# A change to a kernel

A Trainium2 kernel in raw Bass. Each change is traced through the code before it is run; then its result is given, and at the end why.

## The inputs

From the reference program:

~~~python
kernel_name = 'mk_dlrm_tower_d1_rec_r8_7b6139'
~~~

The reference program's inputs, by name, type and shape:

~~~text
dense_ctx: float32 [512, 16]
ids: int32 [512, 39]
tbl_0: float32 [12500, 16]
tbl_1: float32 [1250, 16]
tbl_2: float32 [1250, 16]
tbl_3: float32 [1250, 16]
tbl_4: float32 [1250, 16]
tbl_5: float32 [1250, 16]
tbl_6: float32 [125000, 16]
tbl_7: float32 [1000, 16]
tbl_8: float32 [1250, 16]
tbl_9: float32 [12500, 16]
tbl_10: float32 [1250, 16]
tbl_11: float32 [125000, 16]
tbl_12: float32 [1000, 16]
tbl_13: float32 [125000, 16]
tbl_14: float32 [1000, 16]
tbl_15: float32 [12500, 16]
tbl_16: float32 [12500, 16]
tbl_17: float32 [125000, 16]
tbl_18: float32 [1000, 16]
tbl_19: float32 [125000, 16]
tbl_20: float32 [1250, 16]
tbl_21: float32 [1250, 16]
tbl_22: float32 [1000, 16]
tbl_23: float32 [1000, 16]
tbl_24: float32 [125000, 16]
tbl_25: float32 [12500, 16]
tbl_26: float32 [125000, 16]
tbl_27: float32 [12500, 16]
tbl_28: float32 [1250, 16]
tbl_29: float32 [125000, 16]
tbl_30: float32 [1250, 16]
tbl_31: float32 [12500, 16]
tbl_32: float32 [125000, 16]
tbl_33: float32 [1250, 16]
tbl_34: float32 [125000, 16]
tbl_35: float32 [125000, 16]
tbl_36: float32 [1250, 16]
tbl_37: float32 [1000, 16]
tbl_38: float32 [125000, 16]
W_top1: float32 [400, 512]
b_top1: float32 [512]
W_top2: float32 [512, 256]
b_top2: float32 [256]
W_top3: float32 [256, 1]
L0_rec_W0: float32 [128, 1521]
L0_rec_b0: float32 [128]
L0_rec_W1: float32 [128, 4992]
L0_rec_b1: float32 [128]
L0_rec_W2: float32 [128, 4992]
L0_rec_b2: float32 [128]
~~~

## The kernel

This version passes the check below. Parts that the changes do not touch are left out, as marked.

~~~python
from contextlib import ExitStack
import concourse.bass as bass
from concourse import mybir
F32 = mybir.dt.float32
F32R = mybir.dt.float32r
I32 = mybir.dt.int32
U32 = mybir.dt.uint32
ALU = mybir.AluOpType
ACT = mybir.ActivationFunctionType
AX = mybir.AxisListType
P = 128
B, NF, D, H = 512, 39, 16, 128
CH = B // P
SPC = 4
STEPS = CH * SPC
N = B * D // STEPS
BS = N // D
JL, KL = 8, 16
NJ = 5
NK0 = 3
NK1 = H // KL
ROWS_X0 = NK0 * KL
JLAST = NF - (NJ - 1) * JL
GB = P // D
GRP = N // P
NG = NF + 1
L0_TILES = [(0, 0, 0), (1, 0, 0), (0, 1, 1), (1, 1, 1), (2, 1, 0), (3, 1, 0), (4, 0, 1), (4, 1, 1), (4, 2, 0)]
L0_UNITS = [(0, 2), (2, 2), (4, 2), (6, 2), (8, 1)]
SPLIT_J = (0, 2, 3)
L1_UNITS = [(J, K) for half in (0, 4) for K in (half, half + 2) for J in range(NJ)]
HALF = len(L1_UNITS) // 2
UNITS = ([("L1", u) for u in L1_UNITS[:HALF]] + [("L0", u) for u in L0_UNITS] +
         [("L1", u) for u in L1_UNITS[HALF:]])
NU = len(UNITS)
L0_AT = HALF
L0_END = HALF + len(L0_UNITS)
def is_split(i):
    kind, u = UNITS[i]
    return kind == "L1" and u[0] in SPLIT_J
SPLIT_PER_STEP = sum(is_split(i) for i in range(NU))
WHOLE_PER_STEP = NU - SPLIT_PER_STEP
RING_W = 4
RING_S = 3
assert SPC * SPLIT_PER_STEP % RING_S == 0 and SPC * WHOLE_PER_STEP % RING_W == 0
class Step:
    def __init__(self, c, q, has_next=True):
        self.c, self.q, self.has_next = c, q, has_next
        self.static = isinstance(c, int)
    def count(self, per_step, const):
        return self.c * (SPC * per_step) + (per_step * self.q + const)
    def units(self):
        if self.q == -1 and self.static and self.c == 0:
            return list(range(L0_AT, L0_END))
        if not self.has_next:
            return list(range(L0_AT)) + list(range(L0_END, NU))
        return list(range(NU))
    def place(self, i, split):
        before = sum(is_split(u) == split for u in self.units() if u < i)
        if self.q == -1:
            return before, before
        per = SPLIT_PER_STEP if split else WHOLE_PER_STEP
        const = before + sum(is_split(u) == split for u in range(L0_AT, L0_END))
        return self.count(per, const), per * self.q + const
    def done(self, i, split):
        per = SPLIT_PER_STEP if split else WHOLE_PER_STEP
        first = sum(is_split(u) == split for u in range(L0_AT, L0_END))
        upto = sum(is_split(u) == split for u in self.units() if u <= i)
        if self.q == -1:
            return upto
        return self.count(per, first + upto)
def wait(eng, sem, value):
    if isinstance(value, int) and value <= 0:
        return
    eng.wait_ge(sem, value)
def build(nc, dense_ctx, ids, tables, w_top1, b_top1, w_top2, b_top2, w_top3, w0, b0, w1, b1, w2, b2,
          ident_in, mask_in, out):
    ctx = ExitStack()
    with ctx:
        def sb(name, shape, dt=F32):
            return ctx.enter_context(nc.sbuf_tensor(name, shape, dt))
        def ps(name):
            return ctx.enter_context(nc.psum_tensor(name, [P, 512], F32))
        def sem(name):
            return ctx.enter_context(nc.semaphore(name))
        x0_dram = nc.dram_tensor("x0_scratch", [ROWS_X0, B * D], F32).ap()
        x1_dram = nc.dram_tensor("x1_scratch", [STEPS, H, N], F32).ap()
        l1_tiles = [(J, K + m) for (J, K) in L1_UNITS for m in range(2)]
        l1_split = [t for t in l1_tiles if t[0] in SPLIT_J]
        l1_whole = [t for t in l1_tiles if t[0] not in SPLIT_J]
        w1_head = sb("w1_head", [P, len(l1_split), H], F32R)
        w1_tail = sb("w1_tail", [P, len(l1_split), H], F32R)
        w1_whole = sb("w1_whole", [P, len(l1_whole), H])
        w0_tiles = sb("w0_tiles", [P, len(L0_TILES), H])
        w2_tiles = sb("w2_tiles", [P, NF, H])
        ident = sb("ident", [P, P])
        mask = sb("mask", [P, GB])
        bias = sb("bias", [P, 3])
        bias16 = sb("bias16", [P, 1])
        bias_top = sb("bias_top", [P, 6])
        wt3 = sb("wt3", [P, 2])
        dense = sb("dense", [P, CH, 16])
        dense_t = sb("dense_t", [16, B])
        g_sum = sb("g_sum", [P, NG, P])
        raw = g_sum[:, 0:NF, :].rearrange("p a b -> p (a b)")
        rep_j = sb("rep_j", [P, 2, NJ, N])
# ... lines 106 to 123 left out
        z0 = sb("z0", [P, B])
        z1 = sb("z1", [P, B])
        z2 = sb("z2", [P, B])
        wt1 = rep_j[:, 0, 0:4, :]
        wt2 = rep_k[:].rearrange("p a n -> p (a n)")[:, 0:4 * 256].rearrange("p (t m) -> p t m", t=4)
        h1 = rep_x1[:, 0:4, :]
        h2 = rep_x1[:, 4:6, :]
        y_sb = sb("y_sb", [1, B])
        acc1 = [ps("acc1_even"), ps("acc1_odd")]
        acc0 = ps("acc0")
        turn_x2_ps = ps("turn_x2")
        turn_x0 = ps("turn_x0")
        g_ps = [ps("g_even"), ps("g_odd")]
        z2_ps = ps("z2_ps")
        ld_const, ld_w0, ld_w1, ld_w2, ld_top = sem("ld_const"), sem("ld_w0"), sem("ld_w1"), sem("ld_w2"), sem("ld_top")
        ld_dense = sem("ld_dense")
        ld_idx, gathered = sem("ld_idx"), sem("gathered")
        x0_stored, x1_stored = sem("x0_stored"), sem("x1_stored")
        ld_rep_j, ld_rep_k, ld_x1_a, ld_x1_b = sem("ld_rep_j"), sem("ld_rep_k"), sem("ld_x1_a"), sem("ld_x1_b")
        out_stored = sem("out_stored")
        sp_passed, pe_passed, pool_passed = sem("sp_passed"), sem("pe_passed"), sem("pool_passed")
        w0_staged, w0_zeroed, w_turned, w_copied, w_tailed = (sem("w0_staged"), sem("w0_zeroed"), sem("w_turned"),
# ... lines 146 to 148 left out
        full_ready, head_ready, tail_ready, split_used = (sem("full_ready"), sem("head_ready"), sem("tail_ready"),
                                                          sem("split_used"))
        x1_made, x2_made, z0_made = sem("x1_made"), sem("x2_made"), sem("z0_made")
# ... lines 152 to 154 left out
        g_summed, g_made, z1_made, z2_summed, z2_made = (sem("g_summed"), sem("g_made"), sem("z1_made"),
                                                         sem("z2_summed"), sem("z2_made"))
        dense_turned, dense_made = sem("dense_turned"), sem("dense_made")
        h1_summed, h1_made, h2_summed, h2_made, y_summed, y_made = (
            sem("h1_summed"), sem("h1_made"), sem("h2_summed"), sem("h2_made"), sem("y_summed"), sem("y_made"))
        w1_view = raw.rearrange("h (j k) -> h j k", j=NF).rearrange("h j (l g) -> h j l g", g=NK1)
        turns = []
        def w1_source(J, K):
            return w1_view[:, J * JL:min(J * JL + JL, NF), :, K]
# ... lines 164 to 166 left out
        for kind, tiles in (("split", l1_split), ("whole", l1_whole)):
# ... lines 168 to 175 left out
        last_w1_turn = len(turns)
# ... lines 177 to 180 left out
        splits_upto = [sum(t[2] == "split" for t in turns[:g + 1]) for g in range(len(turns))]
        def turn_dst(kind, rows, a, n):
            dst = {"w0": w0_tiles, "split": w1_head, "whole": w1_whole, "w2": w2_tiles}[kind]
            return dst[0:rows, a:a + n, :]
        PE_TURN_X2, PE_G = 5, (9, 16)
        PE_EMB = (3, 8, 13, 18)
        PE_X0P = (9, 13, 17, 21)
        PE_Z2 = 21
        DVE_SUM_X1 = 21
        LAG = 2
        def used(eng, st, i):
            wait(eng, split_used if is_split(i) else whole_used, st.done(i, is_split(i)))
        def k_rows(J):
            return JLAST * KL if J == NJ - 1 else P
        block = ctx.enter_context(nc.Block())
        @block.sync
        def _(sp):
            def settle():
                sp.sem_inc(sp_passed, 1)
            sp.dma_start(ident[:], ident_in).then_inc(ld_const, 16)
            sp.dma_start(mask[:], mask_in).then_inc(ld_const, 16)
            for i, b_ in enumerate((b0, b1, b2)):
                sp.dma_start(bias[:, i:i + 1], b_.rearrange("(p o) -> p o", o=1)).then_inc(ld_const, 16)
            sp.dma_start(w0_raw, w0).then_inc(ld_w0, 16)
            sp.dma_start(raw, w1).then_inc(ld_w1, 16)
            def store_x0(c):
                sp.wait_ge(x0_made, c * 4 + 4)
                settle()
                sp.dma_start(x0_dram[:, bass.ds(c * (P * D), P * D)], x0_sb[0:ROWS_X0, :]).then_inc(x0_stored, 16)
            def load_rep(st, q):
                settle()
                cols = bass.ds(st.count(N, 0), N)
                for J in range(NJ):
                    src = x0_dram[J * JL:(J + 1) * JL, cols].unsqueeze(1).to_broadcast([JL, KL, N])
                    sp.dma_start(rep_j[:, q % 2, J], src).then_inc(ld_rep_j, 16)
                for K in range(NK0):
                    src = x0_dram[K * KL:(K + 1) * KL, cols].unsqueeze(0).to_broadcast([JL, KL, N])
                    sp.dma_start(rep_k[:, K], src).then_inc(ld_rep_k, 16)
            def mults_done(st, i):
                settle()
                wait(sp, whole_ready, st.done(i, False))
                settle()
                if SPLIT_PER_STEP:
                    wait(sp, full_ready, st.done(i, True))
                    settle()
            def load_x1(st, half, semaphore):
                settle()
                src = x1_dram[bass.ds(st.count(1, 0), 1)].rearrange("s (l g) n -> (s l) g n", g=NK1)
                src = src[:, half * 4:half * 4 + 4, :].rearrange("l g n -> l (g n)").unsqueeze(0).to_broadcast([JL, KL, 4 * N])
                sp.dma_start(rep_x1[:, half * 4:half * 4 + 4, :], src).then_inc(semaphore, 16)
            def store_x1(st):
                wait(sp, x1_made, st.count(1, 1))
                settle()
                dst = x1_dram[bass.ds(st.count(1, 0), 1)].rearrange("s k n -> (s k) n")
                sp.dma_start(dst, x1_sb[:]).then_inc(x1_stored, 16)
                wait(sp, x1_stored, st.count(16, 16))
                settle()
            for t in range(2):
                sp.dma_start(wt3[:, t:t + 1], w_top3[t * P:(t + 1) * P]).then_inc(ld_dense, 16)
            for t in range(6):
                b_ = b_top1[t * P:(t + 1) * P] if t < 4 else b_top2[(t - 4) * P:(t - 3) * P]
                sp.dma_start(bias_top[:, t:t + 1], b_.rearrange("(p o) -> p o", o=1)).then_inc(ld_dense, 16)
            sp.dma_start(dense[:], dense_ctx.rearrange("(c p) f -> p c f", p=P)).then_inc(ld_dense, 16)
            sp.wait_ge(w_turned, last_w1_turn)
            sp.dma_start(raw, w2).then_inc(ld_w2, 16)
            store_x0(0)
            sp.wait_ge(x0_stored, 16)
            load_rep(Step(0, 0), 0)
            store_x1(Step(0, 0))
            load_x1(Step(0, 0), 0, ld_x1_a)
            def step(c, q, has_next=True, chunk_after=False):
                st, prev, nxt = Step(c, q, has_next), Step(c, q - 1), Step(c, q + 1)
                mults_done(prev, NU - 1)
                load_x1(st, 1, ld_x1_b)
                if not has_next:
                    sp.dma_start(wt1[:, 0:3, :], w_top1[0:3 * P].rearrange("(t p) m -> p t m", p=P)).then_inc(ld_top, 16)
                    sp.dma_start(wt1[0:16, 3, :], w_top1[3 * P:3 * P + 16]).then_inc(ld_top, 16)
                    sp.dma_start(wt2, w_top2.rearrange("(t p) m -> p t m", p=P)).then_inc(ld_top, 16)
                    return
                if q == 3 and chunk_after:
                    wait(sp, x0_stored, c * 16 + 32)
                load_rep(nxt, q + 1)
                store_x1(nxt)
                mults_done(st, L0_AT - 1)
                load_x1(nxt, 0, ld_x1_a)
                if q == 2 and chunk_after:
                    store_x0(c + 1)
            step(0, 0)
            step(0, 1)
            with sp.Fori(0, CH - 1) as c:
                for q in range(2, 6):
                    step(c, q, chunk_after=True)
            for q in range(2, 4):
                step(CH - 1, q, has_next=q < 3)
            sp.wait_ge(y_made, 1)
            sp.dma_start(out.rearrange("b o -> o b"), y_sb[:]).then_inc(out_stored, 16)
            sp.wait_ge(out_stored, 16)
        @block.gpsimd
        def _(pool):
            nc.gpsimd.memset(x0_sb[:], 0.0).then_inc(x0_zeroed, 1)
            def gather(c):
                if not (isinstance(c, int) and c == 0):
                    pool.wait_ge(gathered, c * (16 * NF))
                pool.dma_start(idx[:], ids[bass.ds(c * P, P), :]).then_inc(ld_idx, 16)
                pool.wait_ge(ld_idx, c * 16 + 16)
                if not (isinstance(c, int) and c == 0):
                    pool.wait_ge(emb_turned, c * 4)
                pool.sem_inc(pool_passed, 1)
                for f in range(NF):
                    pool.indirect_dma_start(
                        out=emb[:, f, :], out_offset=None, in_=tables[f],
                        in_offset=bass.IndirectOffsetOnAxis(ap=idx[:, f:f + 1].bitcast(U32), axis=0)
                    ).then_inc(gathered, 16)
            gather(0)
            with pool.Fori(1, CH) as c:
                gather(c)
        @block.tensor
        def _(pe):
            turned = [0]
            def turn_weights(g):
                srcs, rows, kind, _ = turns[g]
                if g >= len(turn_bank):
                    old = g - len(turn_bank)
                    pe.wait_ge(w_copied, old + 1)
                    wait(pe, w_tailed, splits_upto[old])
                for m, src in enumerate(srcs):
                    mm = pe.transpose(turn_bank[g % len(turn_bank)][0:rows, m * P:(m + 1) * P], src, ident[:])
                mm.then_inc(w_turned, 1)
            def turn_emb(c, part):
                if part == 0:
                    pe.wait_ge(gathered, c * (16 * NF) + 16 * NF)
                    wait(pe, x0p_made, c * 4)
                wait(pe, x0_made, c * 4 + part)
                pe.sem_inc(pe_passed, 1)
                for m in range(4):
                    mm = pe.transpose(turn_x0[0:NF, m * P:(m + 1) * P], emb[:, :, 4 * part + m], ident[:])
                mm.then_inc(emb_turned, 1)
            def turn_x0p(c, part):
                if part == 0:
                    pe.wait_ge(x0_made, c * 4 + 4)
                wait(pe, x0p_made, c * 4 + part)
                for m in range(GRP):
                    g = part * GRP + m
                    mm = pe.transpose(turn_x0[:, m * P:(m + 1) * P], x0_sb[:, g * P:(g + 1) * P], ident[:])
                mm.then_inc(x0_turned, 1)
            def unit(st, i):
                kind, u = UNITS[i]
                split = is_split(i)
                count, at = st.place(i, split)
                slot = at % (RING_S if split else RING_W)
                wait(pe, tail_ready if split else whole_ready, count + 1)
                if kind == "L0":
                    tiles = [(w0_tiles[:, t], P, t == 0, t == len(L0_TILES) - 1) for t in range(u[0], u[0] + u[1])]
                    acc = acc0
                    if i == L0_AT:
                        wait(pe, x1_made, st.count(1, 1))
                else:
                    J, K = u
                    tiles = []
                    for m in range(2):
                        r, first = k_rows(J), i == 0 and m == 0
                        last = i == NU - 1 and m == 1
                        if split:
                            n = l1_split.index((J, K + m))
                            tiles.append(((w1_head[0:r, n], w1_tail[0:r, n]), r, first, last))
                        else:
                            tiles.append((w1_whole[0:r, l1_whole.index((J, K + m))], r, first, last))
                    acc = acc1[st.q % 2]
                    if i == 0:
                        wait(pe, x2_made, st.count(1, -1))
                for m, (w, r, first, last) in enumerate(tiles):
                    if split:
                        head, tail = z_head[0:r, slot, m], z_tail[0:r, slot, m]
                        pe.matmul(acc[:], w[0], head, start=first, stop=False)
                        pe.matmul(acc[:], w[0], tail, start=False, stop=False)
                        mm = pe.matmul(acc[:], w[1], head, start=False, stop=last)
                    else:
                        mm = pe.matmul(acc[:], w, z_whole[0:r, slot, m], start=first, stop=last)
                mm.then_inc(split_used if split else whole_used, 1)
            def turn_x2(st):
                wait(pe, x2_made, st.count(1, 1))
                wait(pe, x2p_made, st.count(1, 0))
                for g in range(GRP):
                    mm = pe.transpose(turn_x2_ps[:, g * P:(g + 1) * P], x2_sb[:, g * P:(g + 1) * P], ident[:])
                mm.then_inc(x2_turned, 1)
            def g_products(st, groups):
                if groups[0] == 0:
                    wait(pe, x2p_made, st.count(1, 1))
                    wait(pe, blk_made, st.count(1, 1))
                for g in groups:
                    if g >= 2:
                        pe.wait_ge(g_made, st.count(GRP, g - 1))
                    pe.matmul(g_ps[g % 2][:, 0:NG * GB], x2_p[:, g], x0_blk[:, g].rearrange("p j b -> p (j b)"),
                              start=True, stop=True).then_inc(g_summed, 1)
            def l2_product(c):
                wait(pe, g_made, c * (GRP * SPC) + GRP * SPC)
                for j in range(NF):
                    mm = pe.matmul(z2_ps[:, 0:P], w2_tiles[:, j], g_sum[:, j, :], start=j == 0, stop=j == NF - 1)
                mm.then_inc(z2_summed, 1)
            def step(c, q, has_next=True, chunk_next=None):
                st, prev = Step(c, q, has_next), Step(c, q - 1)
                for i in st.units():
                    if not (st.static and c * SPC + q == 0):
                        if i == PE_TURN_X2:
                            turn_x2(prev)
                        if i in PE_G:
                            g_products(prev, (0, 1) if i == PE_G[0] else (2, 3))
                    if q == 2 and chunk_next is not None and i in PE_EMB:
                        turn_emb(chunk_next, PE_EMB.index(i))
                    if q == 4 and i in PE_X0P:
                        turn_x0p(chunk_next, PE_X0P.index(i))
                    if q == 4 and i == PE_Z2:
                        l2_product(c)
                    unit(st, i)
            pe.wait_ge(ld_const, 16 * 5)
            pe.wait_ge(w0_staged, len(L0_TILES))
            for g in range(last_w1_turn):
                if turns[g][2] != "w0":
                    pe.wait_ge(ld_w1, 16)
                turn_weights(g)
            for part in range(4):
                turn_emb(0, part)
            for part in range(SPC):
                turn_x0p(0, part)
            pe.wait_ge(ld_dense, 16 * 9)
            for m in range(CH):
                mm = pe.transpose(acc0[0:16, m * P:(m + 1) * P], dense[:, m], ident[:])
            mm.then_inc(dense_turned, 1)
            pe.wait_ge(ld_w2, 16)
            for g in range(last_w1_turn, len(turns)):
                turn_weights(g)
            pe.wait_ge(dense_made, 1)
            pe.wait_ge(w_copied, len(turns))
            wait(pe, w_tailed, splits_upto[-1])
            first = Step(0, -1)
            for i in first.units():
                unit(first, i)
            step(0, 0)
            step(0, 1)
            with pe.Fori(0, CH - 1) as c:
                for q in range(2, 6):
                    step(c, q, chunk_next=c + 1)
            for q in range(2, 4):
                step(CH - 1, q, has_next=q < 3)
            last = Step(CH - 1, 3, False)
            turn_x2(last)
            g_products(last, (0, 1))
            g_products(last, (2, 3))
            l2_product(CH - 1)
            pe.wait_ge(ld_top, 16 * 3)
            pe.wait_ge(z1_made, CH)
            pe.wait_ge(z0_made, STEPS)
            banks = [acc1[0], acc1[1], acc0, turn_x2_ps]
            for m in range(4):
                cols = slice(m * P, (m + 1) * P)
                pe.matmul(banks[m][:], wt1[0:16, 3, cols], dense_t[:], start=True, stop=False)
                pe.matmul(banks[m][:], wt1[:, 0, cols], z0[:], start=False, stop=False)
                pe.matmul(banks[m][:], wt1[:, 1, cols], z1[:], start=False, stop=False)
            pe.wait_ge(z2_made, CH)
            for m in range(4):
                cols = slice(m * P, (m + 1) * P)
                pe.matmul(banks[m][:], wt1[:, 2, cols], z2[:], start=False, stop=True).then_inc(h1_summed, 1)
            for t in range(4):
                pe.wait_ge(h1_made, t + 1)
                for m in range(2):
                    mm = pe.matmul(g_ps[m][:], wt2[:, t, m * P:(m + 1) * P], h1[:, t], start=t == 0, stop=t == 3)
                    if t == 3:
                        mm.then_inc(h2_summed, 1)
            for t in range(2):
                pe.wait_ge(h2_made, t + 1)
                mm = pe.matmul(turn_x0[0:1, :], wt3[:, t:t + 1], h2[:, t], start=t == 0, stop=t == 1)
            mm.then_inc(y_summed, 1)
        @block.vector
        def _(dve):
            nc.vector.memset(w0_sym, 0.0).then_inc(w0_zeroed, 1)
            dve.wait_ge(w0_zeroed, 1)
            dve.wait_ge(ld_w0, 16)
            w0_jk = w0_raw.rearrange("h (j k) -> h j k", j=NF)
            for t, (J, K, both) in enumerate(L0_TILES):
# ... lines 460 to 480 left out
            def operands(st, i):
                kind, u = UNITS[i]
                if kind == "L0":
                    slot = (st.q + 1) % 2
                    tiles = L0_TILES[u[0]:u[0] + u[1]]
                    J, K = tiles[0][0], tiles[0][1]
                    if len(tiles) == 1:
                        return rep_j[:, slot, J:J + 1], rep_k[:, K:K + 1]
                    if tiles[1][0] > J:
                        return rep_j[:, slot, J:J + 2], rep_k[:, K:K + 1].to_broadcast([P, 2, N])
                    return rep_j[:, slot, J:J + 1].to_broadcast([P, 2, N]), rep_k[:, K:K + 2]
                J, K = u
                return rep_j[:, st.q % 2, J:J + 1].to_broadcast([P, 2, N]), rep_x1[:, K:K + 2]
            def tail(st, i):
                count, at = st.place(i, True)
                slot = at % RING_S
                dve.wait_ge(head_ready, count + 1)
                wait(dve, split_used, count + (1 - RING_S))
                nc.vector.tensor_tensor(z_tail[:, slot], z_full[:, slot],
                                        z_head[:, slot].bitcast(F32), ALU.subtract).then_inc(tail_ready, 1)
            def product(st, i):
                split = is_split(i)
                count, at = st.place(i, split)
                slot = at % (RING_S if split else RING_W)
                if i == L0_AT:
                    dve.wait_ge(ld_rep_j, st.count(16 * NJ, 32 * NJ))
                    dve.wait_ge(ld_rep_k, st.count(16 * NK0, 32 * NK0))
                if i == 0:
                    dve.wait_ge(ld_x1_a, st.count(16, 16))
                if i == L0_END:
                    dve.wait_ge(ld_x1_b, st.count(16, 16))
                in0, in1 = operands(st, i)
                tiles = in0.shape[1]
                if split:
                    wait(dve, tail_ready, count + (1 - RING_S))
                    nc.vector.tensor_tensor(z_full[:, slot], in0, in1, ALU.mult).then_inc(full_ready, 1)
                else:
                    wait(dve, whole_used, count + (1 - RING_W))
                    nc.vector.tensor_tensor(z_whole[:, slot, 0:tiles], in0, in1, ALU.mult).then_inc(whole_ready, 1)
            def sum_x1(st):
                dve.wait_ge(x1_made, st.count(1, 1))
                nc.vector.tensor_reduce(z0[:, bass.ds(st.count(BS, 0), BS)], x1_sb[:].rearrange("p (b d) -> p b d", d=D),
                                        AX.X, ALU.add).then_inc(z0_made, 1)
            def step(c, q, has_next=True):
                st = Step(c, q, has_next)
                late = None
                for i in st.units():
                    product(st, i)
                    if late is not None:
                        tail(st, late)
                    late = i if is_split(i) else None
                    if i == DVE_SUM_X1 and has_next and q >= 0:
                        sum_x1(Step(c, q + 1))
            dve.wait_ge(w_turned, sum(t[2] == "w0" for t in turns))
            step(0, -1)
            sum_x1(Step(0, 0))
            step(0, 0)
            step(0, 1)
            with dve.Fori(0, CH - 1) as c:
# ... lines 540 to 544 left out
        def _(act):
            act.wait_ge(ld_const, 16 * 5)
            def copy_turned(g):
                srcs, rows, kind, a = turns[g]
                act.wait_ge(w_turned, g + 1)
                m = len(srcs)
                nc.scalar.activation(turn_dst(kind, rows, a, m),
                                     turn_bank[g % len(turn_bank)][0:rows, 0:m * P].rearrange("p (t h) -> p t h", t=m),
                                     ACT.Copy).then_inc(w_copied, 1)
            def copy_emb(c, part):
                if part == 0:
                    wait(act, x0_stored, c * 16)
                    wait(act, x0_turned, c * SPC)
                act.wait_ge(emb_turned, c * 4 + (part + 1))
                dst = x0_sb[0:NF, :].rearrange("j (b d) -> j b d", d=D)[:, :, 4 * part:4 * part + 4]
                nc.scalar.activation(dst.rearrange("j b m -> j m b"),
                                     turn_x0[0:NF, :].rearrange("j (m b) -> j m b", m=4), ACT.Copy).then_inc(x0_made, 1)
            def copy_x0p(c, part):
                act.wait_ge(x0_turned, c * SPC + (part + 1))
                nc.scalar.activation(x0_p[:, part * GRP:(part + 1) * GRP, :],
                                     turn_x0[:].rearrange("p (g j) -> p g j", g=GRP)[:, :, 0:NF],
                                     ACT.Copy).then_inc(x0p_made, 1)
            def make_x1(st):
                used(act, Step(st.c, st.q - 1), L0_END - 1)
                wait(act, x1_stored, st.count(16, 0))
                wait(act, z0_made, st.count(1, 0))
                nc.scalar.activation(x1_sb[:], acc0[:], ACT.Identity, bias=bias[:, 0:1]).then_inc(x1_made, 1)
            def make_x2(st):
                used(act, st, NU - 1)
                wait(act, x2_turned, st.count(1, 0))
                nc.scalar.activation(x2_sb[:], acc1[st.q % 2][:], ACT.Identity, bias=bias[:, 1:2]).then_inc(x2_made, 1)
            def make_blk(st):
                wait(act, g_summed, st.count(GRP, 0))
                part = st.q % SPC
                act.wait_ge(x0p_made, st.count(1, SPC - part))
                for b_ in range(GB):
                    ins = nc.scalar.activation(x0_blk[:, :, 0:NF, b_], x0_p[:, part * GRP:(part + 1) * GRP, :], ACT.Copy,
                                               scale=mask[:, b_:b_ + 1])
                ins.then_inc(blk_made, 1)
            def make_x2p(st):
                act.wait_ge(x2_turned, st.count(1, 1))
                wait(act, g_summed, st.count(GRP, 0))
                nc.scalar.activation(x2_p[:], turn_x2_ps[:].rearrange("p (g h) -> p g h", g=GRP),
                                     ACT.Copy).then_inc(x2p_made, 1)
            def copy_g(st, groups):
                if st.q % SPC == 0 and groups[0] == 0:
                    wait(act, z2_summed, st.c + st.q // SPC)
                for g in groups:
                    act.wait_ge(g_summed, st.count(GRP, g + 1))
                    b_ = (st.q % SPC) * BS + g * GB
                    nc.scalar.activation(g_sum[:, :, b_:b_ + GB],
                                         g_ps[g % 2][:, 0:NG * GB].rearrange("p (j b) -> p j b", b=GB),
                                         ACT.Copy).then_inc(g_made, 1)
            def make_z1(c):
                act.wait_ge(g_made, c * (SPC * GRP) + SPC * GRP)
                nc.scalar.activation(z1[:, bass.ds(c * P, P)], g_sum[:, NF, :], ACT.Copy).then_inc(z1_made, 1)
            def make_z2(c):
                act.wait_ge(z2_summed, c + 1)
                nc.scalar.activation(z2[:, bass.ds(c * P, P)], z2_ps[:, 0:P], ACT.Identity,
                                     bias=bias16[:]).then_inc(z2_made, 1)
            def head(st, i):
                count, at = st.place(i, True)
                slot = at % RING_S
                act.wait_ge(full_ready, count + 1)
                wait(act, split_used, count + (1 - RING_S))
                nc.scalar.activation(z_head[:, slot], z_full[:, slot], ACT.Copy).then_inc(head_ready, 1)
            def step(c, q, has_next=True, chunk_next=None):
                st, prev = Step(c, q, has_next), Step(c, q - 1)
                first = st.static and c * SPC + q == 0
                for i in st.units():
                    if is_split(i):
                        head(st, i)
                    if not first:
                        if i == 2:
                            make_x2(prev)
                        if i == 3:
                            make_blk(prev)
                        if i == PE_TURN_X2 + LAG:
                            make_x2p(prev)
                        if i == PE_G[0] + LAG or (not has_next and i == L0_END):
                            copy_g(prev, (0, 1))
                        if i == PE_G[1] + LAG:
                            copy_g(prev, (2, 3))
                    if q == 2 and chunk_next is not None and i - LAG in PE_EMB:
                        copy_emb(chunk_next, PE_EMB.index(i - LAG))
                    if q == 4 and i - LAG in PE_X0P:
                        copy_x0p(chunk_next, PE_X0P.index(i - LAG))
                    if i == L0_END + LAG and has_next:
                        make_x1(Step(c, q + 1))
                    if q == 4 and i == PE_G[1] + LAG + 1:
                        make_z1(c)
                    if q == 4 and i == PE_Z2 + LAG:
                        make_z2(c)
            for g in range(last_w1_turn):
                copy_turned(g)
            act.wait_ge(x0_zeroed, 1)
            for part in range(4):
                copy_emb(0, part)
            for part in range(SPC):
                copy_x0p(0, part)
            act.wait_ge(dense_turned, 1)
            nc.scalar.activation(dense_t[:], acc0[0:16, :], ACT.Copy).then_inc(dense_made, 1)
            for g in range(last_w1_turn, len(turns)):
                copy_turned(g)
            make_x1(Step(0, 0))
            act.wait_ge(blk_ones, GRP)
            act.wait_ge(b2_scaled, 1)
            step(0, 0)
            step(0, 1)
# ... lines 654 to 663 left out
            copy_g(last, (2, 3))
            make_z1(CH - 1)
            make_z2(CH - 1)
            banks = [acc1[0], acc1[1], acc0, turn_x2_ps]
            for t in range(4):
                act.wait_ge(h1_summed, t + 1)
                nc.scalar.activation(h1[:, t], banks[t][:], ACT.Relu, bias=bias_top[:, t:t + 1]).then_inc(h1_made, 1)
            for t in range(2):
                act.wait_ge(h2_summed, t + 1)
                nc.scalar.activation(h2[:, t], g_ps[t][:], ACT.Relu, bias=bias_top[:, 4 + t:5 + t]).then_inc(h2_made, 1)
            act.wait_ge(y_summed, 1)
            nc.scalar.activation(y_sb[:], turn_x0[0:1, :], ACT.Copy).then_inc(y_made, 1)
def kernel(**inputs):
    import numpy as _np
    import concourse.bacc as _bacc
# ... lines 679 to 682 left out
    def take(name, a):
        a = _np.ascontiguousarray(a)
        arrays[f"in_{name}"] = a
        return nc.dram_tensor(f"in_{name}", a.shape, _mybir.dt.from_np(a.dtype), kind="ExternalInput").ap()
    ap = {name: take(name, a) for name, a in inputs.items()}
    ident = take("ident", _np.eye(128, dtype=_np.float32))
    mask = take("mask", _np.repeat(_np.eye(8, dtype=_np.float32), 16, axis=0))
    out = nc.dram_tensor("out", (512, 1), _mybir.dt.float32, kind="ExternalOutput").ap()
# ... lines 691 to 696 left out
~~~

## The check

Each version is built for the chip and then run in the instruction-level simulator with its race detector on. The run must end, and the outputs must be finite and agree with the reference within bounds. A version can fail by a data race, a semaphore race, a deadlock, NaN or inf, wrong values, a read of memory that it has not written, or a refusal by the build. The simulator fills memory that was never written with NaN and refuses most reads of bytes that still belong to an earlier tile.

## Change 1, to the kernel above

~~~diff
--- before.py
+++ after.py
@@ -26,18 +26,21 @@
 NG = NF + 1
 L0_TILES = [(0, 0, 0), (1, 0, 0), (0, 1, 1), (1, 1, 1), (2, 1, 0), (3, 1, 0), (4, 0, 1), (4, 1, 1), (4, 2, 0)]
 L0_UNITS = [(0, 2), (2, 2), (4, 2), (6, 2), (8, 1)]
-SPLIT_J = (0, 2, 3)
-L1_UNITS = [(J, K) for half in (0, 4) for K in (half, half + 2) for J in range(NJ)]
-HALF = len(L1_UNITS) // 2
-UNITS = ([("L1", u) for u in L1_UNITS[:HALF]] + [("L0", u) for u in L0_UNITS] +
-         [("L1", u) for u in L1_UNITS[HALF:]])
+A_UNITS = [(J, K) for K in (0, 2) for J in range(NJ)]
+B_UNITS = [(J, K) for K in (4, 6) for J in range(NJ)]
+UNITS = ([("A", u) for u in A_UNITS] + [("B", u) for u in B_UNITS])
+L0_FIRST = 7
+for n_, u_ in enumerate(L0_UNITS):
+    UNITS.insert(L0_FIRST + 2 * n_, ("L0", u_))
 NU = len(UNITS)
-L0_AT = HALF
-L0_END = HALF + len(L0_UNITS)
+L0_ALL = [i for i, (kind, _) in enumerate(UNITS) if kind == "L0"]
+L0_LAST = L0_ALL[-1]
+A_LAST = max(i for i, (kind, _) in enumerate(UNITS) if kind == "A")
+B_FIRST = min(i for i, (kind, _) in enumerate(UNITS) if kind == "B")
+SPLIT = [i for i in range(0, NU - 1, 2) if i not in L0_ALL]
 def is_split(i):
-    kind, u = UNITS[i]
-    return kind == "L1" and u[0] in SPLIT_J
-SPLIT_PER_STEP = sum(is_split(i) for i in range(NU))
+    return i in SPLIT
+SPLIT_PER_STEP = len(SPLIT)
 WHOLE_PER_STEP = NU - SPLIT_PER_STEP
 RING_W = 4
 RING_S = 3
@@ -49,25 +52,25 @@
     def count(self, per_step, const):
         return self.c * (SPC * per_step) + (per_step * self.q + const)
     def units(self):
-        if self.q == -1 and self.static and self.c == 0:
-            return list(range(L0_AT, L0_END))
+        if self.q == -1:
+            return L0_ALL
+        rest = [i for i in range(NU) if i not in L0_ALL]
         if not self.has_next:
-            return list(range(L0_AT)) + list(range(L0_END, NU))
+            return rest
+        if self.static and self.c * SPC + self.q == 0:
+            return L0_ALL + rest
         return list(range(NU))
-    def place(self, i, split):
-        before = sum(is_split(u) == split for u in self.units() if u < i)
+    def place(self, i, split, through=0):
+        order = self.units()
+        upto = order if i is None else order[:order.index(i) + through]
+        before = sum(is_split(u) == split for u in upto)
         if self.q == -1:
             return before, before
         per = SPLIT_PER_STEP if split else WHOLE_PER_STEP
-        const = before + sum(is_split(u) == split for u in range(L0_AT, L0_END))
+        const = before + sum(is_split(u) == split for u in L0_ALL)
         return self.count(per, const), per * self.q + const
     def done(self, i, split):
-        per = SPLIT_PER_STEP if split else WHOLE_PER_STEP
-        first = sum(is_split(u) == split for u in range(L0_AT, L0_END))
-        upto = sum(is_split(u) == split for u in self.units() if u <= i)
-        if self.q == -1:
-            return upto
-        return self.count(per, first + upto)
+        return self.place(i, split, 1)[0]
 def wait(eng, sem, value):
     if isinstance(value, int) and value <= 0:
         return
@@ -84,9 +87,10 @@
             return ctx.enter_context(nc.semaphore(name))
         x0_dram = nc.dram_tensor("x0_scratch", [ROWS_X0, B * D], F32).ap()
         x1_dram = nc.dram_tensor("x1_scratch", [STEPS, H, N], F32).ap()
-        l1_tiles = [(J, K + m) for (J, K) in L1_UNITS for m in range(2)]
-        l1_split = [t for t in l1_tiles if t[0] in SPLIT_J]
-        l1_whole = [t for t in l1_tiles if t[0] not in SPLIT_J]
+        l1_split, l1_whole = ([(u[0], u[1] + m) for i, (kind, u) in enumerate(UNITS) if kind != "L0"
+                               and is_split(i) == split for m in range(2)] for split in (True, False))
+        l1_split.sort(key=lambda t: t[0] == NJ - 1)
+        l1_whole.sort(key=lambda t: t[0] == NJ - 1)
         w1_head = sb("w1_head", [P, len(l1_split), H], F32R)
         w1_tail = sb("w1_tail", [P, len(l1_split), H], F32R)
         w1_whole = sb("w1_whole", [P, len(l1_whole), H])
@@ -135,11 +139,13 @@
         turn_x0 = ps("turn_x0")
         g_ps = [ps("g_even"), ps("g_odd")]
         z2_ps = ps("z2_ps")
+        h1_ps = [acc1[0], acc0, turn_x0, acc1[1]]
         ld_const, ld_w0, ld_w1, ld_w2, ld_top = sem("ld_const"), sem("ld_w0"), sem("ld_w1"), sem("ld_w2"), sem("ld_top")
         ld_dense = sem("ld_dense")
         ld_idx, gathered = sem("ld_idx"), sem("gathered")
         x0_stored, x1_stored = sem("x0_stored"), sem("x1_stored")
-        ld_rep_j, ld_rep_k, ld_x1_a, ld_x1_b = sem("ld_rep_j"), sem("ld_rep_k"), sem("ld_x1_a"), sem("ld_x1_b")
+        ld_rep_j = [sem("ld_rep_j_even"), sem("ld_rep_j_odd")]
+        ld_rep_k, ld_x1_a, ld_x1_b = sem("ld_rep_k"), sem("ld_x1_a"), sem("ld_x1_b")
         out_stored = sem("out_stored")
         sp_passed, pe_passed, pool_passed = sem("sp_passed"), sem("pe_passed"), sem("pool_passed")
         w0_staged, w0_zeroed, w_turned, w_copied, w_tailed = (sem("w0_staged"), sem("w0_zeroed"), sem("w_turned"),
@@ -186,7 +192,7 @@
         PE_EMB = (3, 8, 13, 18)
         PE_X0P = (9, 13, 17, 21)
         PE_Z2 = 21
-        DVE_SUM_X1 = 21
+        DVE_LAG = 5
         LAG = 2
         def used(eng, st, i):
             wait(eng, split_used if is_split(i) else whole_used, st.done(i, is_split(i)))
@@ -207,12 +213,15 @@
                 sp.wait_ge(x0_made, c * 4 + 4)
                 settle()
                 sp.dma_start(x0_dram[:, bass.ds(c * (P * D), P * D)], x0_sb[0:ROWS_X0, :]).then_inc(x0_stored, 16)
-            def load_rep(st, q):
+            def load_rep_j(st):
                 settle()
                 cols = bass.ds(st.count(N, 0), N)
                 for J in range(NJ):
                     src = x0_dram[J * JL:(J + 1) * JL, cols].unsqueeze(1).to_broadcast([JL, KL, N])
-                    sp.dma_start(rep_j[:, q % 2, J], src).then_inc(ld_rep_j, 16)
+                    sp.dma_start(rep_j[:, st.q % 2, J], src).then_inc(ld_rep_j[st.q % 2], 16)
+            def load_rep_k(st):
+                settle()
+                cols = bass.ds(st.count(N, 0), N)
                 for K in range(NK0):
                     src = x0_dram[K * KL:(K + 1) * KL, cols].unsqueeze(0).to_broadcast([JL, KL, N])
                     sp.dma_start(rep_k[:, K], src).then_inc(ld_rep_k, 16)
@@ -220,9 +229,8 @@
                 settle()
                 wait(sp, whole_ready, st.done(i, False))
                 settle()
-                if SPLIT_PER_STEP:
-                    wait(sp, full_ready, st.done(i, True))
-                    settle()
+                wait(sp, full_ready, st.done(i, True))
+                settle()
             def load_x1(st, half, semaphore):
                 settle()
                 src = x1_dram[bass.ds(st.count(1, 0), 1)].rearrange("s (l g) n -> (s l) g n", g=NK1)
@@ -245,12 +253,20 @@
             sp.dma_start(raw, w2).then_inc(ld_w2, 16)
             store_x0(0)
             sp.wait_ge(x0_stored, 16)
-            load_rep(Step(0, 0), 0)
+            load_rep_j(Step(0, 0))
+            load_rep_k(Step(0, 0))
+            load_rep_j(Step(0, 1))
+            mults_done(Step(0, -1), None)
+            load_rep_k(Step(0, 1))
             store_x1(Step(0, 0))
             load_x1(Step(0, 0), 0, ld_x1_a)
+            load_x1(Step(0, 0), 1, ld_x1_b)
+            store_x1(Step(0, 1))
+            mults_done(Step(0, 0), A_LAST)
+            load_x1(Step(0, 1), 0, ld_x1_a)
             def step(c, q, has_next=True, chunk_after=False):
                 st, prev, nxt = Step(c, q, has_next), Step(c, q - 1), Step(c, q + 1)
-                mults_done(prev, NU - 1)
+                mults_done(prev, None)
                 load_x1(st, 1, ld_x1_b)
                 if not has_next:
                     sp.dma_start(wt1[:, 0:3, :], w_top1[0:3 * P].rearrange("(t p) m -> p t m", p=P)).then_inc(ld_top, 16)
@@ -259,13 +275,13 @@
                     return
                 if q == 3 and chunk_after:
                     wait(sp, x0_stored, c * 16 + 32)
-                load_rep(nxt, q + 1)
+                load_rep_j(nxt)
+                load_rep_k(nxt)
                 store_x1(nxt)
-                mults_done(st, L0_AT - 1)
+                mults_done(st, A_LAST)
                 load_x1(nxt, 0, ld_x1_a)
                 if q == 2 and chunk_after:
                     store_x0(c + 1)
-            step(0, 0)
             step(0, 1)
             with sp.Fori(0, CH - 1) as c:
                 for q in range(2, 6):
@@ -332,7 +348,7 @@
                 if kind == "L0":
                     tiles = [(w0_tiles[:, t], P, t == 0, t == len(L0_TILES) - 1) for t in range(u[0], u[0] + u[1])]
                     acc = acc0
-                    if i == L0_AT:
+                    if i == L0_FIRST:
                         wait(pe, x1_made, st.count(1, 1))
                 else:
                     J, K = u
@@ -379,17 +395,17 @@
                 mm.then_inc(z2_summed, 1)
             def step(c, q, has_next=True, chunk_next=None):
                 st, prev = Step(c, q, has_next), Step(c, q - 1)
-                for i in st.units():
+                for n, i in enumerate(st.units()):
                     if not (st.static and c * SPC + q == 0):
-                        if i == PE_TURN_X2:
+                        if n == PE_TURN_X2:
                             turn_x2(prev)
-                        if i in PE_G:
-                            g_products(prev, (0, 1) if i == PE_G[0] else (2, 3))
-                    if q == 2 and chunk_next is not None and i in PE_EMB:
-                        turn_emb(chunk_next, PE_EMB.index(i))
-                    if q == 4 and i in PE_X0P:
-                        turn_x0p(chunk_next, PE_X0P.index(i))
-                    if q == 4 and i == PE_Z2:
+                        if n in PE_G:
+                            g_products(prev, (0, 1) if n == PE_G[0] else (2, 3))
+                    if q == 2 and chunk_next is not None and n in PE_EMB:
+                        turn_emb(chunk_next, PE_EMB.index(n))
+                    if q == 4 and n in PE_X0P:
+                        turn_x0p(chunk_next, PE_X0P.index(n))
+                    if q == 4 and n == PE_Z2:
                         l2_product(c)
                     unit(st, i)
             pe.wait_ge(ld_const, 16 * 5)
@@ -398,23 +414,22 @@
                 if turns[g][2] != "w0":
                     pe.wait_ge(ld_w1, 16)
                 turn_weights(g)
-            for part in range(4):
-                turn_emb(0, part)
-            for part in range(SPC):
-                turn_x0p(0, part)
-            pe.wait_ge(ld_dense, 16 * 9)
-            for m in range(CH):
-                mm = pe.transpose(acc0[0:16, m * P:(m + 1) * P], dense[:, m], ident[:])
-            mm.then_inc(dense_turned, 1)
             pe.wait_ge(ld_w2, 16)
             for g in range(last_w1_turn, len(turns)):
                 turn_weights(g)
-            pe.wait_ge(dense_made, 1)
+            pe.wait_ge(ld_dense, 16 * 9)
             pe.wait_ge(w_copied, len(turns))
             wait(pe, w_tailed, splits_upto[-1])
+            for m in range(CH):
+                mm = pe.transpose(z2_ps[0:16, m * P:(m + 1) * P], dense[:, m], ident[:])
+            mm.then_inc(dense_turned, 1)
+            for part in range(4):
+                turn_emb(0, part)
             first = Step(0, -1)
             for i in first.units():
                 unit(first, i)
+            for part in range(SPC):
+                turn_x0p(0, part)
             step(0, 0)
             step(0, 1)
             with pe.Fori(0, CH - 1) as c:
@@ -423,23 +438,31 @@
             for q in range(2, 4):
                 step(CH - 1, q, has_next=q < 3)
             last = Step(CH - 1, 3, False)
+            def top1(m, t, **flags):
+                rhs = (z0[:], z1[:], z2[:], dense_t[:])[t]
+                w = wt1[0:16, 3, m * P:(m + 1) * P] if t == 3 else wt1[:, t, m * P:(m + 1) * P]
+                return pe.matmul(h1_ps[m][:], w, rhs, **{"start": False, "stop": False, **flags})
+            pe.wait_ge(ld_top, 16 * 3)
+            pe.wait_ge(z0_made, STEPS)
+            pe.wait_ge(dense_made, 1)
+            top1(0, 3, start=True)
+            top1(0, 0)
             turn_x2(last)
+            top1(1, 3, start=True)
+            top1(1, 0)
             g_products(last, (0, 1))
+            top1(2, 3, start=True)
+            top1(2, 0)
             g_products(last, (2, 3))
+            top1(3, 3, start=True)
+            top1(3, 0)
+            pe.wait_ge(z1_made, CH)
+            for m in range(4):
+                top1(m, 1)
             l2_product(CH - 1)
-            pe.wait_ge(ld_top, 16 * 3)
-            pe.wait_ge(z1_made, CH)
-            pe.wait_ge(z0_made, STEPS)
-            banks = [acc1[0], acc1[1], acc0, turn_x2_ps]
-            for m in range(4):
-                cols = slice(m * P, (m + 1) * P)
-                pe.matmul(banks[m][:], wt1[0:16, 3, cols], dense_t[:], start=True, stop=False)
-                pe.matmul(banks[m][:], wt1[:, 0, cols], z0[:], start=False, stop=False)
-                pe.matmul(banks[m][:], wt1[:, 1, cols], z1[:], start=False, stop=False)
             pe.wait_ge(z2_made, CH)
             for m in range(4):
-                cols = slice(m * P, (m + 1) * P)
-                pe.matmul(banks[m][:], wt1[:, 2, cols], z2[:], start=False, stop=True).then_inc(h1_summed, 1)
+                top1(m, 2, stop=True).then_inc(h1_summed, 1)
             for t in range(4):
                 pe.wait_ge(h1_made, t + 1)
                 for m in range(2):
@@ -448,7 +471,7 @@
                         mm.then_inc(h2_summed, 1)
             for t in range(2):
                 pe.wait_ge(h2_made, t + 1)
-                mm = pe.matmul(turn_x0[0:1, :], wt3[:, t:t + 1], h2[:, t], start=t == 0, stop=t == 1)
+                mm = pe.matmul(turn_x2_ps[0:1, :], wt3[:, t:t + 1], h2[:, t], start=t == 0, stop=t == 1)
             mm.then_inc(y_summed, 1)
         @block.vector
         def _(dve):
@@ -502,12 +525,13 @@
                 split = is_split(i)
                 count, at = st.place(i, split)
                 slot = at % (RING_S if split else RING_W)
-                if i == L0_AT:
-                    dve.wait_ge(ld_rep_j, st.count(16 * NJ, 32 * NJ))
+                if i == L0_FIRST:
+                    nq = st.q + 1
+                    dve.wait_ge(ld_rep_j[nq % 2], st.c * (16 * NJ * SPC // 2) + 16 * NJ * (nq // 2 + 1))
                     dve.wait_ge(ld_rep_k, st.count(16 * NK0, 32 * NK0))
                 if i == 0:
                     dve.wait_ge(ld_x1_a, st.count(16, 16))
-                if i == L0_END:
+                if i == B_FIRST:
                     dve.wait_ge(ld_x1_b, st.count(16, 16))
                 in0, in1 = operands(st, i)
                 tiles = in0.shape[1]
@@ -524,16 +548,18 @@
             def step(c, q, has_next=True):
                 st = Step(c, q, has_next)
                 late = None
-                for i in st.units():
+                order = st.units()
+                for n, i in enumerate(order):
                     product(st, i)
                     if late is not None:
                         tail(st, late)
                     late = i if is_split(i) else None
-                    if i == DVE_SUM_X1 and has_next and q >= 0:
+                    if st.static and c * SPC + q == 0 and n == order.index(L0_LAST):
+                        sum_x1(st)
+                    if has_next and q >= 0 and n == order.index(L0_LAST) + DVE_LAG:
                         sum_x1(Step(c, q + 1))
             dve.wait_ge(w_turned, sum(t[2] == "w0" for t in turns))
             step(0, -1)
-            sum_x1(Step(0, 0))
             step(0, 0)
             step(0, 1)
             with dve.Fori(0, CH - 1) as c:
@@ -565,7 +591,7 @@
                                      turn_x0[:].rearrange("p (g j) -> p g j", g=GRP)[:, :, 0:NF],
                                      ACT.Copy).then_inc(x0p_made, 1)
             def make_x1(st):
-                used(act, Step(st.c, st.q - 1), L0_END - 1)
+                used(act, Step(st.c, st.q - 1), L0_LAST)
                 wait(act, x1_stored, st.count(16, 0))
                 wait(act, z0_made, st.count(1, 0))
                 nc.scalar.activation(x1_sb[:], acc0[:], ACT.Identity, bias=bias[:, 0:1]).then_inc(x1_made, 1)
@@ -611,42 +637,41 @@
             def step(c, q, has_next=True, chunk_next=None):
                 st, prev = Step(c, q, has_next), Step(c, q - 1)
                 first = st.static and c * SPC + q == 0
-                for i in st.units():
+                order = st.units()
+                for n, i in enumerate(order):
                     if is_split(i):
                         head(st, i)
                     if not first:
-                        if i == 2:
+                        if n == 2:
                             make_x2(prev)
-                        if i == 3:
+                        if n == 3:
                             make_blk(prev)
-                        if i == PE_TURN_X2 + LAG:
+                        if n == PE_TURN_X2 + LAG:
                             make_x2p(prev)
-                        if i == PE_G[0] + LAG or (not has_next and i == L0_END):
+                        if n == PE_G[0] + LAG:
                             copy_g(prev, (0, 1))
-                        if i == PE_G[1] + LAG:
+                        if n == PE_G[1] + LAG:
                             copy_g(prev, (2, 3))
-                    if q == 2 and chunk_next is not None and i - LAG in PE_EMB:
-                        copy_emb(chunk_next, PE_EMB.index(i - LAG))
-                    if q == 4 and i - LAG in PE_X0P:
-                        copy_x0p(chunk_next, PE_X0P.index(i - LAG))
-                    if i == L0_END + LAG and has_next:
+                    if q == 2 and chunk_next is not None and n - LAG in PE_EMB:
+                        copy_emb(chunk_next, PE_EMB.index(n - LAG))
+                    if q == 4 and n - LAG in PE_X0P:
+                        copy_x0p(chunk_next, PE_X0P.index(n - LAG))
+                    if has_next and n == order.index(L0_LAST) + LAG:
                         make_x1(Step(c, q + 1))
-                    if q == 4 and i == PE_G[1] + LAG + 1:
+                    if q == 4 and n == PE_G[1] + LAG + 1:
                         make_z1(c)
-                    if q == 4 and i == PE_Z2 + LAG:
+                    if q == 4 and n == PE_Z2 + LAG:
                         make_z2(c)
-            for g in range(last_w1_turn):
+            for g in range(len(turns)):
                 copy_turned(g)
+            act.wait_ge(dense_turned, 1)
+            nc.scalar.activation(dense_t[:], z2_ps[0:16, :], ACT.Copy).then_inc(dense_made, 1)
             act.wait_ge(x0_zeroed, 1)
             for part in range(4):
                 copy_emb(0, part)
+            make_x1(Step(0, 0))
             for part in range(SPC):
                 copy_x0p(0, part)
-            act.wait_ge(dense_turned, 1)
-            nc.scalar.activation(dense_t[:], acc0[0:16, :], ACT.Copy).then_inc(dense_made, 1)
-            for g in range(last_w1_turn, len(turns)):
-                copy_turned(g)
-            make_x1(Step(0, 0))
             act.wait_ge(blk_ones, GRP)
             act.wait_ge(b2_scaled, 1)
             step(0, 0)
@@ -664,15 +689,14 @@
             copy_g(last, (2, 3))
             make_z1(CH - 1)
             make_z2(CH - 1)
-            banks = [acc1[0], acc1[1], acc0, turn_x2_ps]
             for t in range(4):
                 act.wait_ge(h1_summed, t + 1)
-                nc.scalar.activation(h1[:, t], banks[t][:], ACT.Relu, bias=bias_top[:, t:t + 1]).then_inc(h1_made, 1)
+                nc.scalar.activation(h1[:, t], h1_ps[t][:], ACT.Relu, bias=bias_top[:, t:t + 1]).then_inc(h1_made, 1)
             for t in range(2):
                 act.wait_ge(h2_summed, t + 1)
                 nc.scalar.activation(h2[:, t], g_ps[t][:], ACT.Relu, bias=bias_top[:, 4 + t:5 + t]).then_inc(h2_made, 1)
             act.wait_ge(y_summed, 1)
-            nc.scalar.activation(y_sb[:], turn_x0[0:1, :], ACT.Copy).then_inc(y_made, 1)
+            nc.scalar.activation(y_sb[:], turn_x2_ps[0:1, :], ACT.Copy).then_inc(y_made, 1)
 def kernel(**inputs):
     import numpy as _np
     import concourse.bacc as _bacc
~~~

### Trace

1. Hunks in order.
 - Unit tables: `UNITS` becomes A and B units with L0 interleaved, and `SPLIT` is chosen by index.
 - `Step.units/place/done` count through a list order.
 - `l1_split`/`l1_whole` are rebuilt and sorted.
 - `h1_ps` is new, and `ld_rep_j` becomes an even/odd pair.
 - SP: `load_rep` is split in two; the prologue loads step 1 early.
 - PE: hooks go by position `n`; dense moves to `z2_ps`; w2 turns come earlier; the tail uses `top1`, with y in `turn_x2_ps`.
 - DVE: new rep waits, `B_FIRST`, and moved `sum_x1`.
 - ACT: hooks by `n`; the prologue is reordered.

2. Tables. Inserting at 7, 9, 11, 13, 15 gives A at 0-6, 8, 10, 12, L0 at 7, 9, 11, 13, 15, and B at 14, 16-24. `NU` = 25, `A_LAST` = 12, `B_FIRST` = 14, `L0_LAST` = 15. `SPLIT` is the even indices 0..22, 12 of them, leaving 13 whole. Both were 12 and 13 before, so 48 % 3 = 0 and 52 % 4 = 0 hold. Split tiles are 24 and whole tiles 16, so the weight buffers keep their sizes.

3. Weights. Units 4 and 12 are J = 4 and now split, with 112 rows. The sort puts 20 full-row tiles before 4 short ones, and 12 before 4. PE slices `w1_head[0:r, n]`, `w1_tail[0:r, n]` and `z_head[0:r, slot, m]`, so rows 112-127 are not read there. The lines that group turns and write `w1_tail` are left out; `turns` carries `rows` and `turn_dst` uses `dst[0:rows, ...]`. Nothing printed contradicts a row-correct tail.

4. Counts. Does `place` agree with emission in the three orders? Step -1 gives 5 whole. Step (0,0) runs `L0_ALL + rest`: its L0 units count 5+0..5+4, and `done(L0_LAST)` is 10. `done(12)` there is 5+5+3 = 13 whole and 7 split, matching the emitted products. A middle step: whole units through 15 are 1,3,5,7,9,11,13,15, eight, so 13q+13. The last step: 8 whole plus 5 gives 13·15+13 = 208 = 5+195+8. All agree, and the slots continue modulo 4 and 3.

5. Accumulation. Every order starts its L1 units with 0 and ends with 24, so `start=first` and `stop=last` bracket acc1. L0 interleaves into `acc0`, another bank. The Trainium skill's PSUM page says `first_mm` clears bits only in its own bank and quadrants, so the interleaving is harmless. `i == L0_FIRST` waits `x1_made` ≥ q+1 before restarting `acc0`, which is after ACT read it.

6. SP prologue. rep_j[0], rep_k(0), rep_j[1] load after `x0_stored` 16. Could overwriting rep_k race with step -1? `mults_done(Step(0, -1), None)` waits `whole_ready` 5, all five readers. Its split value is 0 and is skipped. Then `ld_rep_k` reaches 96, which is what DVE asks at q = 0 (`st.count(48, 96)`).

7. Semaphore `ld_rep_j`. Step 0's and step 1's loads can be in flight together. With one semaphore, increments could mix; the DMA page warns of exactly this sharing. The pair prevents it: DVE waits `ld_rep_j[0]` ≥ 80, then `[1]` ≥ 80, then `[0]` ≥ 160. At register c, nq = 6: 160c+320, and loads so far are (2c+4)·80. Equal. The next load to a parity follows `mults_done(prev, None)`, hence follows the earlier wait.

8. rep_x1. A reads K 0..3, B reads 4..7. Half 0 for step q+1 loads after `mults_done(st, A_LAST)`; half 1 for step q after all of q-1. In the prologue, halves a and b of step 0 load after `store_x1(Step(0, 0))`, and step 1's half a after 13 whole and 7 split products. Safe.

9. Startup cycle. ACT copies all turns, dense, emb, then `make_x1(Step(0,0))`, then x0p. PE runs turns, dense, emb, the five L0 units, then `turn_x0p`. Does `make_x1` wait on something behind x0p? It needs `whole_used` 5, supplied before `turn_x0p`. w2 needs `ld_w2`, issued by SP after `last_w1_turn` turns and before `store_x0(0)`. No loop. DVE in step (0,0): the fifth L0 product needs `whole_used` 6, so PE's first L0 of step 0, which needs `x1_made` 1 and x0p turns; ACT supplies both without needing DVE's later work. `sum_x1(st)` comes at n = 4, before ACT's `make_x1(Step(0, 1))` at n = 6, which needs `z0_made` 1 and `x1_stored` 16. SP stores step 0 before it awaits `x1_made` 2. It flows.

10. Ring with consecutive splits. In step (0,0) and the last step, 6, 8, 10, 12, 14, 16 are adjacent splits, and `tail` lags by one. Product k waits `tail_ready` ≥ k-2, that is tail k-3, while tails through k-2 are already issued. Head k waits `split_used` ≥ k-2, whose unit k-3 needs only that tail. No stall. Unit 24 is whole, so no tail is dropped at the end.

11. Middle-step hooks. ACT n = 2 makes x2, PE n = 5 turns it, ACT n = 7 copies; PE n = 9 products, ACT n = 11 copies; PE n = 16, ACT n = 18. `make_x1` at ACT n = 17 needs PE unit 15, which precedes PE's n = 16 hook. DVE's `sum_x1` at n = 20 needs that `make_x1`, which with the `head` of unit 16 before it needs products through 16. Emb at 3/8/13/18 against 5/10/15/20, x0p at 9..21 against 11..23, z2 at 21 against 23: each producer comes first. The last step has 20 entries, so n = 18 still exists and the old special case is not needed.

12. Dense in `z2_ps`. The transposes follow `w_copied` ≥ `len(turns)` and the `w_tailed` wait, so a turning bank there would be free. `l2_product(0)` writes it only after `g_made` 16, set by later ACT work; ScalarE is strict FIFO by the skill. PE waits `dense_made` before reading `dense_t`.

13. Tail banks. `top1(0)` writes acc1[0], last read by `make_x2(step 14)`; `turn_x2(prev)` in step 15 already waited for it. acc0: `z0_made` 16 follows `x1_made` 16. turn_x0: its last ACT read was in chunk 3's x0p copy, earlier than the waited `x2_made`. acc1[1]: `top1(3)` follows `turn_x2(last)`, which waits the last `x2_made`. `turn_x2_ps` for y follows `x2p_made` through `g_products(last)`. wt1 lands in rep_j slot 0, last read in step 14, after `mults_done(prev, None)`; step 15 uses slot 1. `z1_made` 4 needs only g copies, so placing it before `l2_product` makes no cycle. `z2` closes each group with `stop=True`.

14. Weighing. The riskiest new access is the early overwrite of rep_k and the second rep_j load, closed by `mults_done(Step(0, -1), None)` and the semaphore pair. Residual doubt sits in the unseen weight-tail lines for 112-row split tiles and any unseen use of removed names. The printed lines yield no fault; the forecast is a pass.

Verdict before the run: it passes the check (chance of passing: 86 in 100).

### Result

The version passed the check.

## Why change 1 passed

A near version failed with a semaphore race:

~~~text
SemaphoreRace: DVE (I-2521) waits for semaphore $110 ld_rep_j >= 80, which can be met by SP (I-75) (incremented it to 16), SP (I-76) (incremented it to 32), SP (I-77) (incremented it to 48), SP (I-78) (incremented it to 64), SP (I-79) (incremented it to 80) and also by SP (I-78) (incremented it to 64), SP (I-79) (incremented it to 80), SP (I-85) (incremented it to 96), SP (I-86) (incremented it to 112), SP (I-87) (incremented it to 128): on hardware the wait may pass after either.
~~~

From that version to this one:

~~~diff
--- before.py
+++ after.py
@@ -145,5 +145,6 @@
         ld_idx, gathered = sem("ld_idx"), sem("gathered")
         x0_stored, x1_stored = sem("x0_stored"), sem("x1_stored")
-        ld_rep_j, ld_rep_k, ld_x1_a, ld_x1_b = sem("ld_rep_j"), sem("ld_rep_k"), sem("ld_x1_a"), sem("ld_x1_b")
+        ld_rep_j = [sem("ld_rep_j_even"), sem("ld_rep_j_odd")]
+        ld_rep_k, ld_x1_a, ld_x1_b = sem("ld_rep_k"), sem("ld_x1_a"), sem("ld_x1_b")
         out_stored = sem("out_stored")
         sp_passed, pe_passed, pool_passed = sem("sp_passed"), sem("pe_passed"), sem("pool_passed")
@@ -218,5 +219,5 @@
                 for J in range(NJ):
                     src = x0_dram[J * JL:(J + 1) * JL, cols].unsqueeze(1).to_broadcast([JL, KL, N])
-                    sp.dma_start(rep_j[:, st.q % 2, J], src).then_inc(ld_rep_j, 16)
+                    sp.dma_start(rep_j[:, st.q % 2, J], src).then_inc(ld_rep_j[st.q % 2], 16)
             def load_rep_k(st):
                 settle()
@@ -526,5 +527,6 @@
                 slot = at % (RING_S if split else RING_W)
                 if i == L0_FIRST:
-                    dve.wait_ge(ld_rep_j, st.count(16 * NJ, 32 * NJ))
+                    nq = st.q + 1
+                    dve.wait_ge(ld_rep_j[nq % 2], st.c * (16 * NJ * SPC // 2) + 16 * NJ * (nq // 2 + 1))
                     dve.wait_ge(ld_rep_k, st.count(16 * NK0, 32 * NK0))
                 if i == 0:
@@ -553,7 +555,7 @@
                         tail(st, late)
                     late = i if is_split(i) else None
+                    if st.static and c * SPC + q == 0 and n == order.index(L0_LAST):
+                        sum_x1(st)
                     if has_next and q >= 0 and n == order.index(L0_LAST) + DVE_LAG:
-                        if st.static and c * SPC + q == 0:
-                            sum_x1(st)
                         sum_x1(Step(c, q + 1))
             dve.wait_ge(w_turned, sum(t[2] == "w0" for t in turns))
~~~

The easiest place to break is the SP prologue. `load_rep_j(Step(0, 1))` is now issued before any `mults_done`, so ten rep_j loads can be in flight when DVE makes its first rep wait.

In the near version all ten raised one `ld_rep_j`. The message shows the wait `>= 80` being met by I-75 to I-79, likely step 0's five loads. It could also be met by I-78, I-79, I-85, I-86 and I-87, the last three likely step 1's. That sum is also 80 while I-75 to I-77 are still out, so DVE could multiply tiles that have not landed.

The rule is in the message and on the Trainium skill's DMA page: two DMAs in flight must not share a semaphore whose count stands for one of them.

Here `.then_inc(ld_rep_j[st.q % 2], 16)` separates the two groups, and DVE waits on `ld_rep_j[nq % 2]` for `16 * NJ * (nq // 2 + 1)`: 80, 80, 160. The next load of a parity follows `mults_done(prev, None)`, so its earlier wait has passed.

The kernel before the change was safe with one semaphore, because its step 1 load came after `mults_done(prev, NU - 1)`. `ld_rep_k` stays single because `mults_done(Step(0, -1), None)` still precedes its second load.

The trace in hindsight. The forecast was right. Step 9 covered the other lines of the repair, which move `sum_x1(st)` to n = 4: by the printed code, at n = 9 it would sit behind a `tail` whose `head` ACT issues only after `make_x1(Step(0, 1))`, which waits for that sum. Step 7 decided the fault in the message: it named two loads in flight, the mixing under one semaphore, and the parity pair, and its counts recount correctly (160c+320 against (2c+4)·80). Step 6 gave the matching reason for `ld_rep_k`.

Step 3 rested on the left-out lines that group turns and write `w1_tail`, and step 12 on the left-out `turn_bank`. The run settles both for the simulator, along with the startup order of step 9; nothing was run on a chip.

To carry over. When a prefetch is moved ahead of the wait that used to separate two DMA groups, check whether both groups raise one semaphore; if so, and the second group's increments are ordered neither after the wait nor after the first group's increments, a count meant for the first can be met by the second, and giving each in-flight buffer its own, as here, prevents it.
